# A change to a kernel

A Trainium2 kernel in raw Bass. Each change is traced through the code before it is run; then its result is given, and at the end why.

## The inputs

From the reference program:

~~~python
kernel_name = 'mk_decoder_preln_d1_seqx_r4_f8b758'
~~~

The reference program's inputs, by name, type and shape:

~~~text
x: float32 [16, 128, 256]
ctx_512: float32 [16, 128, 128]
L0_attn_w_qkv: float32 [3072, 256]
L0_attn_w_proj: float32 [256, 1024]
L0_attn_b_proj: float32 [256]
L0_xattn_Wq: float32 [256, 1024]
L0_xattn_Wk: float32 [128, 1024]
L0_xattn_Wv: float32 [128, 1024]
L0_xattn_Wo: float32 [1024, 256]
L0_xattn_bo: float32 [256]
L0_ffn_wi_w: float32 [1024, 256]
L0_ffn_wo_w: float32 [256, 1024]
L0_ffn_lora_As: float32 [8, 16, 256]
L0_ffn_lora_Bs: float32 [8, 1024, 16]
L0_ffn_top_k_indices: int32 [2]
L0_ffn_top_k_values: float32 [2]
~~~

## The kernel

This version passes the check below. Parts that the changes do not touch are left out, as marked.

~~~python
import numpy as np
import concourse.bass as bass
from concourse import mybir
from concourse.alu_op_type import AluOpType as ALU
F32 = mybir.dt.float32
F32R = mybir.dt.float32r
BF16 = mybir.dt.bfloat16
I16 = mybir.dt.int16
I32 = mybir.dt.int32
ACT = mybir.ActivationFunctionType
AX = mybir.AxisListType.X
P = 128
B, NT, D = 16, 128, 256
H, DH = 16, 64
E = H * DH
F = 1024
CTX = 128
RANK = 16
GB = 4
G = B // GB
TOK = GB * NT
KD = D // P
NP = H // 2
NF = F // P
FIX = 4096.0
GROW = 1.0 + 2.0 ** -22
LOW = -(8.0 * FIX - 1.0)
EPS = 1e-5
def sbuf_map(nc):
    state = {"at": (nc.sbuf_base + 63) // 64 * 64}
    def place(name, shape, dtype, at=None):
        nbytes = int(np.prod(shape[1:])) * mybir.dt.size(dtype)
        nbytes = (nbytes + 31) // 32 * 32
        if at is None:
            at = state["at"]
            state["at"] = at + nbytes
        return nc.alloc_sbuf_tensor_at(name, list(shape), dtype, offset=at), at, at + nbytes
    return place, state
def block_index(s):
    return 4 * s if s < 4 else 16 + 2 * (s - 4)
BLOCKS = block_index(8)
def build(nc, x, ctxT, wqk, wv, wp, b_proj, wB, bo, wiT, wdT, lora_AT, lora_BT, top_i, top_v, out):
    place, mem = sbuf_map(nc)
    def sb(name, shape, dtype, at=None):
        return place(name, shape, dtype, at)[0]
    x_sb = sb("x_sb", [P, B, D], F32)
    region_a = mem["at"]
    wqk_hi = sb("wqk_hi", [P, NP, KD, 2, P], F32R)
    wqk_lo, wqk_at, _ = place("wqk_lo", [P, NP, KD, 2, P], F32R)
    wv_hi = sb("wv_hi", [P, 2, KD, 512], F32R)
    wv_lo, wv_at, _ = place("wv_lo", [P, 2, KD, 512], F32R)
    region_p = mem["at"]
    wp_hi = sb("wp_hi", [P, NP, D], F32R)
    wp_lo, wp_at, _ = place("wp_lo", [P, NP, D], F32R)
    region_b = mem["at"]
    wB_hi = sb("wB_hi", [P, 6, E], F32R)
    wB_lo, wB_at, _ = place("wB_lo", [P, 6, E], F32R)
# ... lines 58 to 61 left out
    raw_b = sb("raw_b", [P, E], F32)
# ... lines 63 to 97 left out
    lora_sign = sb("lora_sign", [96, 2], F32)
    top_sb = sb("top_sb", [P, 2], F32)
    wi_hi, _, nxt = place("wi_hi", [P, KD, F], F32R, at=region_a)
    wi_lo, wi_at, nxt = place("wi_lo", [P, KD, F], F32R, at=nxt)
    wd_hi, _, nxt = place("wd_hi", [P, NF, D], F32R, at=nxt)
    wd_lo, wd_at, nxt = place("wd_lo", [P, NF, D], F32R, at=nxt)
    p_f, _, nxt = place("p_f", [P, 8, NT], F32, at=nxt)
    cT_raw, _, nxt = place("cT_raw", [P, TOK], F32, at=nxt)
    cT_hi, _, nxt = place("cT_hi", [P, TOK], F32R, at=nxt)
    cT_lo, _, nxt = place("cT_lo", [P, TOK], F32R, at=nxt)
    idx_sb, _, nxt = place("idx_sb", [1, 2], I32, at=nxt)
    assert nxt <= region_p
    wi_raw = sb("wi_raw", [P, KD, F], F32, at=wi_at)
    wd_raw = sb("wd_raw", [P, NF, D], F32, at=wd_at)
    lb1T, _, nxt = place("lb1T", [96, F], F32R, at=region_p)
    lb2T, _, nxt = place("lb2T", [96, F], F32R, at=nxt)
    laT_hi, _, nxt = place("laT_hi", [P, KD, P], F32R, at=nxt)
    laT_lo, _, nxt = place("laT_lo", [P, KD, P], F32R, at=nxt)
    lb_raw, _, nxt = place("lb_raw", [96, F], F32, at=nxt)
    la_raw, _, nxt = place("la_raw", [P, KD, 2 * RANK], F32, at=nxt)
    assert nxt <= region_b
    hid0, _, nxt = place("hid0", [P, 2, TOK], F32, at=region_b)
    relu1, _, nxt = place("relu1", [P, TOK], F32, at=nxt)
    hid, _, nxt = place("hid", [P, TOK], F32, at=nxt)
    lowT, _, nxt = place("lowT", [96, TOK], F32R, at=nxt)
    oT2_hi, _, nxt = place("oT2_hi", [P, TOK], F32R, at=nxt)
    oT2_lo, _, nxt = place("oT2_lo", [P, TOK], F32R, at=nxt)
# ... lines 125 to 127 left out
    banks = [nc.alloc_psum_tensor(f"bank{i}", [P, 512], F32) for i in range(8)]
    y_ps = banks[0:2]
    proj_ps = banks[2:4]
    s_ps = banks[4:6]
    t_ps = banks[6]
    o_ps = banks[7]
    one_ps = banks[2]
    pT_ps = (banks[3], banks[6])
    low_ps = banks[2]
    up_ps = banks[4:8]
    def sem(name):
        return nc.alloc_semaphore(name)
    ld_x = [sem(f"ld_x{g}") for g in range(G)]
    ld_qk = [sem(f"ld_qk{s}") for s in range(NP)]
    ld_v = [sem(f"ld_v{h}") for h in range(2)]
    lh_qk = [sem(f"lh_qk{s}") for s in range(NP)]
    lh_v = [sem(f"lh_v{h}") for h in range(2)]
    lh_wp, lh_wB, lh_wi, lh_wd = (sem(n) for n in ("lh_wp", "lh_wB", "lh_wi", "lh_wd"))
    ld_wp, ld_b, ld_bb, ld_top, out_done = (sem(n) for n in ("ld_wp", "ld_b", "ld_bb", "ld_top", "out_done"))
    ld_wB, ld_ctx, ld_idx = sem("ld_wB"), sem("ld_ctx"), sem("ld_idx")
    ld_wi, ld_wd, ld_la, ld_lb = (sem(n) for n in ("ld_wi", "ld_wd", "ld_la", "ld_lb"))
    w0_lo, w_lo, wB_done, g_tick = sem("w0_lo"), sem("w_lo"), sem("wB_done"), sem("g_tick")
    b_chi, b_clo, b_blk, b_q, b_k, b_v = (
        sem(n) for n in ("b_chi", "b_clo", "b_blk", "b_q", "b_k", "b_v"))
    b_S, b_mx, b_nm, b_e, b_rs, b_p, b_T = (sem(n) for n in ("b_S", "b_mx", "b_nm", "b_e", "b_rs", "b_p", "b_T"))
    b_pT, b_av, b_ohi, b_olo, b_pj = (sem(n) for n in ("b_pT", "b_av", "b_ohi", "b_olo", "b_pj"))
    b_z, b_x = sem("b_z"), sem("b_x")
    g_la, g_lb, cw_lo = sem("g_la"), sem("g_lb"), sem("cw_lo")
    c_t, c_thi, c_tlo, c_u, c_u2 = (sem(n) for n in ("c_t", "c_thi", "c_tlo", "c_u", "c_u2"))
    c_g0, c_r1, c_g, c_ghi, c_glo, c_dn, c_x = (sem(n) for n in ("c_g0", "c_r1", "c_g", "c_ghi", "c_glo", "c_dn", "c_x"))
    g_const, g_rstd, g_pow = sem("g_const"), sem("g_rstd"), sem("g_pow")
# ... lines 159 to 162 left out
    a_S, a_ssgn, a_si, a_clip, a_e = (sem(n) for n in ("a_S", "a_ssgn", "a_si", "a_clip", "a_e"))
    a_rs, a_rsc, a_p, a_T, a_aT = (sem(n) for n in ("a_rs", "a_rsc", "a_p", "a_T", "a_aT"))
    a_av, a_osgn, a_oi, a_ohi, a_olo, a_pj = (sem(n) for n in ("a_av", "a_osgn", "a_oi", "a_ohi", "a_olo", "a_pj"))
    a_z, a_zn, a_zi, a_zf, a_x = (sem(n) for n in ("a_z", "a_zn", "a_zi", "a_zf", "a_x"))
    def wait(eng, s, value):
        if isinstance(value, int) and value <= 0:
            return
        eng.wait_ge(s, value)
    V_LOW = (1, 4)
    QK_LOW = (0, 2, 3, 5, 8, 9, 10, 11)
    WP_LOW = (6, 7)
    def low_part(n):
        if n in V_LOW:
            h = V_LOW.index(n)
            return wv_raw[:, h, :, :], wv_hi[:, h, :, :], wv_lo[:, h, :, :], ld_v[h], lh_v[h]
        if n in WP_LOW:
            part = slice(4 * WP_LOW.index(n), 4 * WP_LOW.index(n) + 4)
            return wp_raw[:, part, :], wp_hi[:, part, :], wp_lo[:, part, :], ld_wp, lh_wp
        s = QK_LOW.index(n)
        return (*(w[:, s, :, :, :].rearrange("p k a c -> p k (a c)") for w in (wqk_raw, wqk_hi, wqk_lo)), ld_qk[s], lh_qk[s])
    wq_hi, wq_lo = ([w[:, i, :] for i in range(KD)] for w in (wB_hi, wB_lo))
    wk_hi, wk_lo = wB_hi[:, 2, :], wB_lo[:, 2, :]
    wvB_hi, wvB_lo = wB_hi[:, 3, :], wB_lo[:, 3, :]
    wo_hi, wo_lo = (w[:, 4:6, :].rearrange("p a (t d) -> p (a t) d", d=D) for w in (wB_hi, wB_lo))
    with nc.Block() as block:
        @block.sync
        def _(sp):
            def load_x(g):
                sp.dma_start(x_sb[:, g * GB:(g + 1) * GB, :],
                             x[g * GB:(g + 1) * GB].rearrange("b p d -> p b d")).then_inc(ld_x[g], 16)
            load_x(0)
            for s in range(2, NP):
                sp.dma_start(wqk_raw[:, s, :, :, :], wqk[:, s, :, :, :]).then_inc(ld_qk[s], 16)
                if s == 2:
                    sp.dma_start(wv_raw[:, 1, :, :], wv[:, 1, :, :]).then_inc(ld_v[1], 16)
                if s == 3:
                    sp.dma_start(wp_raw[:, :, :], wp).then_inc(ld_wp, 16)
            sp.dma_start(bias_a[:, :], b_proj.partition_broadcast(P)).then_inc(ld_b, 16)
            for g in range(1, G):
                load_x(g)
            sp.dma_start(bias_b[:, :], bo.partition_broadcast(P)).then_inc(ld_bb, 16)
            sp.dma_start(top_sb[:, :], top_v.partition_broadcast(P)).then_inc(ld_top, 16)
            sp.dma_start(wB_raw[:, :, :], wB).then_inc(ld_wB, 16)
            sp.wait_ge(a_blk, BLOCKS * G)
            sp.dma_start(idx_sb[:, :], top_i.rearrange("(a k) -> a k", a=1)).then_inc(ld_idx, 16)
            for g in range(G):
                wait(sp, b_clo, g)
                sp.dma_start(cT_raw[:, :], ctxT[:, g * TOK:(g + 1) * TOK]).then_inc(ld_ctx, 16)
                if g == 0:
                    sp.dma_start(wi_raw[:, :, :], wiT).then_inc(ld_wi, 16)
                    sp.dma_start(wd_raw[:, :, :], wdT).then_inc(ld_wd, 16)
                    sp.wait_ge(a_pj, NP * G)
                    sp.wait_ge(ld_idx, 16)
                    for k in range(2):
                        expert = sp.value_load(idx_sb[0:1, k:k + 1], min_val=0, max_val=lora_AT.shape[0] - 1)
                        sp.dma_start(la_raw[:, :, k * RANK:(k + 1) * RANK],
                                     lora_AT[bass.ds(expert, 1), :, :, :].rearrange("a p k r -> p (a k) r")).then_inc(ld_la, 16)
                        for j in range(3):
                            at = 32 * j + k * RANK
                            sp.dma_start(lb_raw[at:at + RANK, :],
                                         lora_BT[bass.ds(expert, 1), :, :].rearrange("a r f -> (a r) f")).then_inc(ld_lb, 16)
            for n in range(2 * G):
                sp.wait_ge(c_x, n + 1)
                sp.dma_start(out[2 * n:2 * n + 2].rearrange("b p d -> p b d"),
                             x_sb[:, 2 * n:2 * n + 2, :]).then_inc(out_done, 16)
            sp.wait_ge(out_done, 16 * 2 * G)
        @block.gpsimd
        def _(pool):
            def load_high(n):
                if n in V_LOW:
                    h = V_LOW.index(n)
                    nc.gpsimd.dma_start(wv_hi[:, h, :, :], wv[:, h, :, :]).then_inc(lh_v[h], 16)
                elif n == WP_LOW[0]:
                    nc.gpsimd.dma_start(wp_hi[:, :, :], wp).then_inc(lh_wp, 16)
                elif n in QK_LOW:
                    s = QK_LOW.index(n)
                    nc.gpsimd.dma_start(wqk_hi[:, s, :, :, :], wqk[:, s, :, :, :]).then_inc(lh_qk[s], 16)
            def make_low(n):
                raw, hi, lo, raw_in, hi_in = low_part(n)
                pool.wait_ge(raw_in, 16)
                pool.wait_ge(hi_in, 16)
                nc.gpsimd.tensor_tensor(lo, raw, hi.bitcast(F32), ALU.subtract).then_inc(w_lo, 1)
            for n in range(3):
                load_high(n)
            nc.gpsimd.memset(ident[:, :], 0.0).then_inc(g_const, 1)
            nc.gpsimd.memset(mhalf[:, :], -0.5).then_inc(g_const, 1)
            nc.gpsimd.memset(growth[:, :], FIX * GROW).then_inc(g_const, 1)
            nc.gpsimd.memset(units[:, 0:G, :], FIX * GROW).then_inc(g_const, 1)
            nc.gpsimd.memset(units[:, G:G + 1, :], 1.0).then_inc(g_const, 1)
            pool.wait_ge(g_const, 5)
            nc.gpsimd.affine_select(out=ident[:, :], in_=ident[:, :], compare_op=ALU.not_equal, fill=1.0,
                                    base=0, pattern=[[-1, P]], channel_multiplier=1).then_inc(g_const, 1)
            load_high(3)
            def inv_std(n, scaled=False):
                wait(pool, ln_mv, n + 1)
                nc.gpsimd.sem_inc(g_tick, 1)
                nc.gpsimd.tensor_scalar(veps[:, :], mv[:, :, 1], EPS, None, ALU.add).then_inc(g_veps, 1)
                wait(pool, g_veps, n + 1)
                i = nc.gpsimd.tensor_tensor(rstd[:, :], veps[:, :], mhalf[:, :], ALU.pow)
                if scaled:
                    i.then_inc(g_pow, 1)
                    wait(pool, g_pow, n + 1)
                    i = nc.gpsimd.tensor_tensor(rstd[:, :], rstd[:, :],
                                                units[:, bass.ds(n, 1), :].rearrange("p a b -> p (a b)"), ALU.mult)
                i.then_inc(g_rstd, 1)
            def a_weights(n):
                wait(pool, a_rs, n + 1)
                nc.gpsimd.tensor_tensor(rsc[:, :], rsum[:, :], growth[:, :], ALU.mult).then_inc(a_rsc, 1)
                wait(pool, a_T, n)
                wait(pool, a_rsc, n + 1)
                nc.gpsimd.sem_inc(g_tick, 1)
                for t in range(8):
                    i = nc.gpsimd.tensor_scalar(p_int[:, t, :], e_sb[:, t, :], rsc[:, t:t + 1], -0.5,
                                                ALU.mult, ALU.add)
                i.then_inc(a_p, 1)
            def a_add_rows(g, j):
                wait(pool, a_zf, 2 * (g - 1) + j + 1)
                nc.gpsimd.sem_inc(g_tick, 1)
                xx = x_sb[:, bass.ds((g - 1) * GB + 2 * j, 2), :].rearrange("p a d -> p (a d)")
                nc.gpsimd.tensor_tensor(xx, xx, raw_b[:, j * TOK:(j + 1) * TOK], ALU.add).then_inc(a_x, 1)
            def a_slot(g, s, first=False):
                if not (first and s == 0):
                    a_weights(NP * g + s - 1)
                if not first and s in (5, 7):
                    a_add_rows(g, (s - 5) // 2)
                if s == 2:
                    inv_std(g + 1, scaled=True)
                if not first and s in (3, 6):
                    chunk = 2 * (g - 1) + (s - 3) // 3
                    raw, hi, lo = (w[:, bass.ds(chunk, 1), :].rearrange("p a e -> p (a e)") for w in (wB_raw, wB_hi, wB_lo))
                    nc.gpsimd.tensor_tensor(lo, raw, hi.bitcast(F32), ALU.subtract).then_inc(wB_done, 1)
            inv_std(0, scaled=True)
            make_low(1)
            make_low(2)
            nc.gpsimd.sem_inc(a_x, 2)
            for s in range(NP):
                a_slot(0, s, first=True)
                for n in ((4, 5), (6, 7, 8), (9, 10, 11), (), (), (), (), ())[s]:
                    load_high(n)
                for n in ((3,), (4, 5), (6, 7), (8,), (9,), (10,), (11,), ())[s]:
                    make_low(n)
                if s == 3:
                    nc.gpsimd.dma_start(wB_hi[:, :, :], wB).then_inc(lh_wB, 16)
            pool.wait_ge(ld_wB, 16)
            pool.wait_ge(lh_wB, 16)
            with pool.Fori(1, G) as g:
                for s in range(NP):
                    a_slot(g, s)
            a_weights(NP * G - 1)
            def b_weights(n):
                wait(pool, b_rs, n + 1)
                wait(pool, b_T, n)
                nc.gpsimd.sem_inc(g_tick, 1)
                for t in range(8):
                    i = nc.gpsimd.tensor_scalar(p_f[:, t, :], e_sb[:, t, :], rsum[:, t:t + 1], 0.0, ALU.mult, ALU.add)
                i.then_inc(b_p, 1)
            def b_slot(g, s, first=False):
                if first and s in (5, 7):
                    a_add_rows(G, (s - 5) // 2)
                if not (first and s == 0):
                    b_weights(NP * g + s - 1)
                if s == 4:
                    inv_std(G + g + 1)
            for s in range(NP):
                b_slot(0, s, first=True)
                if s == 0:
                    nc.gpsimd.dma_start(wi_hi[:, :, :], wiT).then_inc(lh_wi, 16)
                    nc.gpsimd.dma_start(wd_hi[:, :, :], wdT).then_inc(lh_wd, 16)
                if s in (2, 3):
                    if s == 2:
                        pool.wait_ge(ld_wi, 16)
                        pool.wait_ge(lh_wi, 16)
                    nc.gpsimd.tensor_tensor(wi_lo[:, s - 2, :], wi_raw[:, s - 2, :], wi_hi[:, s - 2, :].bitcast(F32),
                                            ALU.subtract).then_inc(cw_lo, 1)
                if s in (4, 6):
                    if s == 4:
                        pool.wait_ge(ld_wd, 16)
                        pool.wait_ge(lh_wd, 16)
                    half = slice(0, 4) if s == 4 else slice(4, 8)
                    nc.gpsimd.tensor_tensor(wd_lo[:, half, :], wd_raw[:, half, :], wd_hi[:, half, :].bitcast(F32),
                                            ALU.subtract).then_inc(cw_lo, 1)
                if s == 5:
                    pool.wait_ge(ld_la, 32)
                    for j in range(4):
                        i = nc.gpsimd.tensor_copy(laT_hi[:, :, 32 * j:32 * j + 32], la_raw[:, :, :])
                    i.then_inc(g_la, 1)
                    pool.wait_ge(g_la, 1)
                    for j in range(4):
                        i = nc.gpsimd.tensor_tensor(laT_lo[:, :, 32 * j:32 * j + 32], la_raw[:, :, :],
                                                    laT_hi[:, :, 32 * j:32 * j + 32].bitcast(F32), ALU.subtract)
                    i.then_inc(cw_lo, 1)
                if s == 7:
                    pool.wait_ge(ld_lb, 16 * 6)
                    nc.gpsimd.memset(lora_sign[:, 0:1], 0.0)
                    nc.gpsimd.memset(lora_sign[:, 1:2], 1.0).then_inc(g_lb, 1)
                    pool.wait_ge(g_lb, 1)
                    for j in range(3):
                        nc.gpsimd.memset(lora_sign[32 * j:32 * j + RANK, 0:1], 1.0)
                        i = nc.gpsimd.memset(lora_sign[32 * j:32 * j + RANK, 1:2], -1.0)
                    i.then_inc(g_lb, 1)
                    for k, lbT in enumerate((lb1T, lb2T)):
                        pool.wait_ge(g_lb, 2 + 3 * k)
                        nc.gpsimd.tensor_scalar(raw_b[0:96, :], lb_raw[:, :], lora_sign[:, k:k + 1], 0.0, ALU.mult,
                                                ALU.add).then_inc(g_lb, 1)
                        pool.wait_ge(g_lb, 3 + 3 * k)
                        nc.gpsimd.tensor_copy(lbT[:, :], raw_b[0:96, :]).then_inc(g_lb, 1)
                        pool.wait_ge(g_lb, 4 + 3 * k)
                        nc.gpsimd.tensor_tensor(lbT[64:96, :], raw_b[64:96, :], lbT[64:96, :].bitcast(F32),
                                                ALU.subtract).then_inc(g_lb, 1)
                        pool.wait_ge(g_lb, 5 + 3 * k)
            with pool.Fori(1, G) as g:
                for s in range(NP):
                    b_slot(g, s)
            b_weights(NP * G - 1)
            pool.wait_ge(b_z, 2 * G)
            pool.wait_ge(b_x, 2 * G - 2)
            nc.gpsimd.sem_inc(g_tick, 1)
            for j in range(2):
                xx = x_sb[:, (G - 1) * GB + 2 * j:(G - 1) * GB + 2 * j + 2, :].rearrange("p a d -> p (a d)")
                nc.gpsimd.tensor_tensor(xx, xx, near0[:, j, :], ALU.add).then_inc(b_x, 1)
            for g in range(G):
                inv_std(2 * G + g + 1)
        @block.tensor
        def _(pe):
            def split3(out_, w_pair, m_pair, first, last, **kw):
                (wh, wl), (mh, ml) = w_pair, m_pair
                pe.matmul(out_, wl, mh, start=first, stop=False, **kw)
                pe.matmul(out_, wh, ml, start=False, stop=False, **kw)
                return pe.matmul(out_, wh, mh, start=False, stop=last, **kw)
            pe.wait_ge(g_const, 6)
            def normed_T(n, prev_reads):
                wait(pe, ln_xn, n + 1)
                prev_reads()
                for kt in range(KD):
                    for b in range(GB):
                        last = pe.transpose(proj_ps[kt][:, b * P:(b + 1) * P], xn[:, b, kt * P:(kt + 1) * P],
                                            ident[:, :])
                    last.then_inc(ln_T, 1)
            def a_block(g, m, weights, moving_tokens, b=None):
                if m < 2:
                    wait(pe, ln_lo, 2 * g + 2)
# ... lines 404 to 415 left out
            def a_transpose(n):
                wait(pe, a_p, n + 1)
                wait(pe, a_aT, n)
                for t in range(8):
                    last = pe.transpose(t_ps[:, t * 64:(t + 1) * 64].bitcast(BF16),
                                        p_int[:, t, :].bitcast(BF16), ident_b[:, :])
                last.then_inc(a_T, 1)
            def a_attend(n, p, v_count):
                wait(pe, a_aT, n + 1)
                wait(pe, a_fx, v_count)
                wait(pe, a_oi, n)
                for b in range(GB):
                    for hh in range(2):
                        h0 = (2 * p + hh) * DH
                        last = pe.matmul(o_ps[hh * DH:(hh + 1) * DH, b * P:(b + 1) * P], v_sb[:, b, h0:h0 + DH],
                                         aT_sb[:, GB * hh + b, :], start=True, stop=True)
                last.then_inc(a_av, 1)
            def project_out(n, p, ready, done, weights, y_free, batches=range(GB)):
                wait(pe, ready, n + 1)
                if p == 0:
                    wait(pe, *y_free)
                for b in batches:
                    first = p == 0 and b % 2 == 0
                    last = split3(y_ps[b // 2][:, (b % 2) * D:(b % 2 + 1) * D],
                                  [t[:, b * P:(b + 1) * P] for t in (oT_hi, oT_lo)],
                                  [w[:, p, :] for w in weights], first, p == NP - 1, skip_group_check=True)
                if GB - 1 in batches:
                    last.then_inc(done, 1)
            def a_scores(n, s, blk):
                wait(pe, a_fx, blk)
                wait(pe, a_si, 2 * n)
                for b in range(GB):
                    for hh in range(2):
                        last = pe.matmul(s_ps[hh][:, b * P:(b + 1) * P],
                                         q_sb[hh * DH:(hh + 1) * DH, s % 2, b * P:(b + 1) * P],
                                         k_sb[hh * DH:(hh + 1) * DH, s % 2, b * P:(b + 1) * P],
                                         start=True, stop=True)
                        if b == GB - 1:
                            last.then_inc(a_S, 1)
            def a_slot(g, s, first=False):
                n = NP * g + s
                base = block_index(s)
                if first and s > 0:
                    wait(pe, w_lo, QK_LOW[s])
                for i in range(2):
                    a_block(g, base + i, [w[:, s, :, i, :] for w in (wqk_hi, wqk_lo)], True)
                lag2 = not (first and s < 2)
                if lag2:
                    a_transpose(n - 2)
                if first and s == 3:
                    wait(pe, w_lo, WP_LOW[1])
                if not (first and s < 3):
                    project_out(n - 3, (s - 3) % NP, a_olo, a_pj, (wp_hi, wp_lo), (a_z, 2 * g))
                if s == NP - 1:
                    normed_T(g + 1, lambda: wait(pe, a_ri, BLOCKS * (g + 1)))
                if lag2:
                    p = (s - 2) % NP
                    gg = g if s >= 2 else g - 1
                    a_attend(n - 2, p, BLOCKS * gg + (block_index(1) + 4 if p < 4 else block_index(3) + 4))
                if first and s in (0, 2):
                    wait(pe, w_lo, V_LOW[s // 2])
                if s < 4:
                    for i in range(2):
                        j = 2 * s + i
                        a_block(g, base + 2 + i, [w[:, j // 4, :, :] for w in (wv_hi, wv_lo)], False, j % 4)
                a_scores(n, s, BLOCKS * g + base + 2)
# ... lines 482 to 520 left out
            def b_transpose(n):
                wait(pe, b_p, n + 1)
                if isinstance(n, int) and n == 0:
                    wait(pe, a_aT, NP * G)
                wait(pe, b_pT, n)
                for hh in range(2):
                    for b in range(GB):
                        last = pe.transpose(pT_ps[hh][:, b * P:(b + 1) * P], p_f[:, GB * hh + b, :], ident[:, :])
                last.then_inc(b_T, 1)
            def b_attend(n, p, v_count):
                wait(pe, b_pT, n + 1)
                wait(pe, b_v, v_count)
                if isinstance(n, int) and n == 0:
                    wait(pe, a_oi, NP * G)
                wait(pe, b_olo, n)
                for b in range(GB):
                    for hh in range(2):
                        h0 = (2 * p + hh) * DH
                        last = pe.matmul(o_ps[hh * DH:(hh + 1) * DH, b * P:(b + 1) * P], v_sb[:, b, h0:h0 + DH],
                                         aT_sb[:, GB * hh + b, :], start=True, stop=True)
                last.then_inc(b_av, 1)
# ... lines 542 to 555 left out
            def b_slot(g, s, first=False, drain=False):
                n = NP * g + s
                lag2 = not (first and s < 2) and not (drain and s >= 2)
                def transposes():
                    if first and s < 2:
                        a_transpose(NP * G + s - 2)
                    if lag2:
                        if s == 0:
                            wait(pe, ln_lo, 2 * (G + g) + 2)
                        b_transpose(n - 2)
                def project(batches=range(GB)):
                    if first and s < 3:
                        project_out(NP * G + s - 3, NP + s - 3, a_olo, a_pj, (wp_hi, wp_lo), None, batches)
                    else:
                        project_out(n - 3, (s - 3) % NP, b_olo, b_pj, (wo_hi, wo_lo),
                                    (a_z, 2 * G) if first else (b_z, 2 * g), batches)
                def attend():
                    if first and s < 2:
                        a_attend(NP * G + s - 2, NP + s - 2, BLOCKS * (G - 1) + block_index(3) + 4)
                    if lag2:
                        p = (s - 2) % NP
                        gg = g if s >= 2 else g - 1
                        b_attend(n - 2, p, 8 * gg + (4 if p < 4 else 8))
                if drain:
                    transposes()
                    project()
                    attend()
                elif first and s == 0:
                    project((0, 1))
                    transposes()
                    b_block(g, s, "q")
                    project((2, 3))
                    b_block(g, s, "v", 0)
                    attend()
                    b_block(g, s, "k")
                elif s == 0:
                    transposes()
                    b_block(g, s, "q")
                    project((0, 1))
                    b_block(g, s, "v", 0)
                    project((2, 3))
                    b_block(g, s, "k")
                    attend()
                else:
                    b_block(g, s, "q")
                    transposes()
                    if s < 4:
                        b_block(g, s, "v", 0)
                    project()
                    b_block(g, s, "k")
                    attend()
                if not drain:
                    if s < 4:
                        b_block(g, s, "v", 1)
                    if s == NP - 1:
                        def free():
                            wait(pe, b_k, n + 1)
                            wait(pe, b_pT, n - 1)
                        normed_T(G + g + 1, free)
                    b_scores(g, n, s)
# ... lines 616 to 622 left out
            def c_slot(g, s, first=False, drain=False):
                n = NF * g + s
                def up():
                    wait(pe, c_r1, n - 3)
                    u = up_ps[s % 4]
                    for kt in range(KD):
                        split3(u[:, :], [w[:, kt, s * P:(s + 1) * P] for w in (wi_hi, wi_lo)],
                               [t[:, kt, :] for t in (xnT_hi, xnT_lo)], kt == 0, False)
                    wait(pe, c_tlo, g + 1)
                    pe.matmul(u[:, :], lb1T[:, s * P:(s + 1) * P], lowT[:, :], start=False, stop=True).then_inc(c_u, 1)
                if not drain and s > 0:
                    up()
# ... lines 635 to 654 left out
                if s == 0 and not drain:
                    wait(pe, ln_lo, 2 * (2 * G + g) + 2)
                    if first:
                        pe.wait_ge(cw_lo, 5)
                        pe.wait_ge(g_lb, 8)
                        pe.wait_ge(b_e, NP * G)
                    for kt in range(KD):
# ... lines 662 to 673 left out
                    c_slot(g, s)
            for s in range(3):
                c_slot(G, s, drain=True)
        @block.scalar
        def _(act):
            for s in range(2):
                nc.scalar.dma_start(wqk_raw[:, s, :, :, :], wqk[:, s, :, :, :]).then_inc(ld_qk[s], 16)
                if s == 0:
                    nc.scalar.dma_start(wv_raw[:, 0, :, :], wv[:, 0, :, :]).then_inc(ld_v[0], 16)
            def xnT_high(n):
                for kt in range(KD):
                    wait(act, ln_T, 2 * n + kt + 1)
                    nc.scalar.copy(xnT_hi[:, kt, :], proj_ps[kt][:, :]).then_inc(ln_hi, 1)
            def sign_of(g, m):
                wait(act, a_blk, BLOCKS * g + m + 1)
                wait(act, a_ri, BLOCKS * g + m - 1)
                nc.scalar.activation(sgn[:, m % 2, :], proj_ps[m % 2][:, :], ACT.Sign).then_inc(a_sgn, 1)
            def a_weightsT(n):
                wait(act, a_T, n + 1)
                wait(act, a_av, n)
                nc.scalar.activation(aT_sb[:, :, :].rearrange("p a t -> p (a t)"), t_ps[:, :].bitcast(I16),
                                     ACT.Copy, scale=GROW / FIX).then_inc(a_aT, 1)
            def a_exp(n, i):
                if i == 0:
                    wait(act, a_p, n)
                    wait(act, a_rs, n)
                wait(act, a_clip, 2 * n + 1 + i)
                for j in range(4):
                    t = 4 * i + j
                    last = nc.scalar.activation(e_sb[:, t, :], si[:, i, j * P:(j + 1) * P], ACT.Exp,
                                                scale=1.0 / FIX, accum_out=sums[:, t:t + 1])
                last.then_inc(a_e, 1)
            def a_out_sign(n):
                wait(act, a_av, n + 1)
                wait(act, a_oi, n)
                nc.scalar.activation(o_sgn[:, :], o_ps[:, :], ACT.Sign).then_inc(a_osgn, 1)
            def a_slot(g, s, first=False):
                n = NP * g + s
                base = block_index(s)
                sign_of(g, base)
                sign_of(g, base + 1)
                lag2 = not (first and s < 2)
                if lag2:
                    a_weightsT(n - 2)
                if not (first and s == 0):
                    a_exp(n - 1, 0)
                    if s == NP - 1:
                        xnT_high(g + 1)
                    a_exp(n - 1, 1)
                if lag2:
                    a_out_sign(n - 2)
                if s < 4:
                    sign_of(g, base + 2)
                    sign_of(g, base + 3)
                for i in range(2):
                    wait(act, a_S, 2 * n + i + 1)
                    wait(act, a_si, 2 * n + i - 1)
                    nc.scalar.activation(s_sgn[:, i, :], s_ps[i][:, :], ACT.Sign).then_inc(a_ssgn, 1)
# ... lines 732 to 737 left out
            def b_slot(g, s, first=False, drain=False):
                n = NP * g + s
                lag2 = not (first and s < 2) and not (drain and s >= 2)
                if not drain:
                    if s == 0:
                        wait(act, ld_ctx, 16 * (g + 1))
                        wait(act, b_blk, BLOCKS * g)
                        nc.scalar.copy(cT_hi[:, :], cT_raw[:, :]).then_inc(b_chi, 1)
                    if first and s == 0:
                        a_weightsT(NP * G - 2)
                    wait(act, b_S, 2 * n - 2)
                    wait(act, b_blk, BLOCKS * g + block_index(s) + 1)
                    if first and s < 2:
                        wait(act, a_S, 2 * (NP * G + s) - 2)
                    nc.scalar.copy(q_sb[:, s % 2, :], one_ps[:, :]).then_inc(b_q, 1)
                if first and s == 1:
                    a_weightsT(NP * G - 1)
                if first and s == 0:
                    a_exp(NP * G - 1, 0)
                    a_exp(NP * G - 1, 1)
                if (not (first and s == 0)) and not (drain and s >= 1):
                    if first and s == 1:
                        wait(act, a_p, NP * G)
                    wait(act, b_p, n - 1)
                    wait(act, b_rs, n - 1)
                    for hh in range(2):
                        wait(act, b_nm, 2 * n - 1 + hh)
                        for t in range(GB * hh, GB * hh + GB):
                            last = nc.scalar.activation(e_sb[:, t, :], s_ps[hh][:, (t % 4) * P:(t % 4 + 1) * P], ACT.Exp,
                                                        bias=neg_max[:, t:t + 1], scale=DH ** -0.5,
                                                        accum_out=sums[:, t:t + 1])
                    last.then_inc(b_e, 1)
                if first and s < 2:
                    a_out_sign(NP * G + s - 2)
                if lag2:
                    wait(act, b_av, n - 1)
                    if first and s == 2:
                        wait(act, a_pj, NP * G)
                    wait(act, b_pj, n - 2)
                    nc.scalar.copy(oT_hi[:, :], o_ps[:, :]).then_inc(b_ohi, 1)
                if s == NP - 1:
                    xnT_high(G + g + 1)
# ... lines 780 to 786 left out
            def c_slot(g, s, first=False, drain=False):
# ... lines 788 to 795 left out
                if s == 0 and not drain:
                    wait(act, c_t, g + 1)
                    nc.scalar.copy(lowT[:, :], low_ps[0:96, :]).then_inc(c_thi, 1)
                if not (first and s < 1) and not (drain and s >= 1):
                    wait(act, c_g, n)
                    if first and s == 1:
                        wait(act, b_pj, NP * G)
                    wait(act, c_dn, n - 2)
                    nc.scalar.copy(tile_hi[p % 2][:, :], hid[:, :]).then_inc(c_ghi, 1)
            for s in range(NF):
                c_slot(0, s, first=True)
# ... lines 807 to 811 left out
        def _(dve):
            V = nc.vector
            def norm_stats(n, g, batches=range(GB)):
                for b in batches:
                    i = V.bn_stats(bn_st[:, b, :], x_sb[:, bass.ds(g * GB + b, 1), :].rearrange("p a d -> p (a d)"))
                if GB - 1 in batches:
                    i.then_inc(ln_bn, 1)
            def add_rows(gp, j, z, done):
                xx = x_sb[:, bass.ds(gp * GB + 2 * j, 2), :].rearrange("p a d -> p (a d)")
                V.tensor_tensor(xx, xx, z, ALU.add).then_inc(done, 1)
            def norm_moments():
                for b in range(GB):
                    i = V.bn_aggr(mv[:, b, :], bn_st[:, b, :])
                i.then_inc(ln_mv, 1)
            def norm_apply(n, g, T_count, batches=range(GB)):
                wait(dve, T_count[0], T_count[1])
                wait(dve, g_rstd, n + 1)
                for b in batches:
                    i = V.tensor_scalar(xn[:, b, :], x_sb[:, bass.ds(g * GB + b, 1), :].rearrange("p a d -> p (a d)"),
                                        mv[:, b, 0:1], rstd[:, b:b + 1], ALU.subtract, ALU.mult)
                if GB - 1 in batches:
                    i.then_inc(ln_xn, 1)
            dve.wait_ge(ld_x[0], 16)
            norm_stats(0, 0)
            dve.wait_ge(ln_bn, 1)
            norm_moments()
            raw, hi, lo, raw_in, hi_in = low_part(0)
            dve.wait_ge(raw_in, 16)
            dve.wait_ge(hi_in, 16)
            V.tensor_tensor(lo, raw, hi.bitcast(F32), ALU.subtract).then_inc(w0_lo, 1)
            norm_apply(0, 0, (ln_T, 0))
            dve.wait_ge(g_const, 6)
            V.tensor_copy(ident_b[:, :], ident[:, :]).then_inc(idb, 1)
            def xnT_low(n):
                for kt in range(KD):
                    wait(dve, ln_hi, 2 * n + kt + 1)
                    V.tensor_tensor(xnT_lo[:, kt, :], proj_ps[kt][:, :], xnT_hi[:, kt, :].bitcast(F32),
                                    ALU.subtract).then_inc(ln_lo, 1)
            def fix_blocks(g, m, dsts, scales):
                for i in range(2):
                    wait(dve, a_sgn, BLOCKS * g + m + i + 1)
                    wait(dve, a_fx, BLOCKS * g + m + i - 1)
                    V.scalar_tensor_tensor(ri[:, i, :], sgn[:, i, :], -0.5, proj_ps[i][:, :],
                                           ALU.mult, ALU.add).then_inc(a_ri, 1)
                for i in range(2):
                    wait(dve, a_ri, BLOCKS * g + m + i + 1)
                    V.tensor_scalar(dsts[i], ri[:, i, :], LOW, scales[i], ALU.max, ALU.mult).then_inc(a_fx, 1)
            def qk(g, s, n):
                wait(dve, a_S, 2 * n - 2)
                m = block_index(s)
                fix_blocks(g, m, (q_sb[:, s % 2, :], k_sb[:, s % 2, :]), (GROW / (FIX * DH ** 0.5), 1.0))
            def a_out(n):
                wait(dve, a_osgn, n + 1)
                wait(dve, a_olo, n)
                V.scalar_tensor_tensor(oi[:, :], o_sgn[:, :], -0.5, o_ps[:, :], ALU.mult, ALU.add).then_inc(a_oi, 1)
                wait(dve, a_oi, n + 1)
                wait(dve, a_pj, n)
                V.tensor_scalar(oT_hi[:, :], oi[:, :], 1.0, None, ALU.mult).then_inc(a_ohi, 1)
                wait(dve, a_ohi, n + 1)
                V.tensor_tensor(oT_lo[:, :], oi[:, :], oT_hi[:, :].bitcast(F32), ALU.subtract).then_inc(a_olo, 1)
            def a_recip(n):
                wait(dve, a_e, 2 * n + 2)
                wait(dve, a_p, n)
                V.reciprocal(rsum[:, :], sums[:, :]).then_inc(a_rs, 1)
            def y_out(g):
                wait(dve, a_pj, NP * g)
                wait(dve, a_x, 2 * g)
                bias = bias_a[:, :].rearrange("p (a d) -> p a d", a=1).broadcast_to([P, 2, D])
                for j in range(2):
                    V.tensor_tensor(raw_b[:, j * TOK:(j + 1) * TOK].rearrange("p (a d) -> p a d", a=2),
                                    y_ps[j][:, :].rearrange("p (a d) -> p a d", a=2), bias, ALU.add).then_inc(a_z, 1)
            def fix_y(g, j, part):
                z, near = raw_b[:, j * TOK:(j + 1) * TOK], near0[:, j, :]
                count = 2 * (g - 1) + j + 1
                if part == 0:
                    wait(dve, a_z, count)
                    V.tensor_scalar(near, z, 0.5, -0.5, ALU.min, ALU.max).then_inc(a_zn, 1)
                    wait(dve, a_zn, count)
                    wait(dve, a_zf, count - 1)
                    V.scalar_tensor_tensor(zi[:, :], z, GROW, near, ALU.mult, ALU.subtract).then_inc(a_zi, 1)
                else:
                    wait(dve, a_zi, count)
                    V.tensor_scalar(z, zi[:, :], LOW, 1.0 / FIX, ALU.max, ALU.mult).then_inc(a_zf, 1)
            def between_groups(g, s, first):
                if s == 1:
                    norm_stats(g + 1, (g + 1) % G)
                if s == 2:
                    norm_moments()
                if not first:
                    for slot, j, part in ((3, 0, 0), (4, 0, 1), (6, 1, 0), (7, 1, 1)):
                        if s == slot:
                            fix_y(g, j, part)
                if s in (4, 5):
                    norm_apply(g + 1, (g + 1) % G, (ln_T, 2 * g + 2), (0, 1) if s == 4 else (2, 3))
            def a_slot(g, s, first=False):
                n = NP * g + s
                base = block_index(s)
                if s == 2:
                    wait(dve, ln_bn, g + 2)
                qk(g, s, n)
                if first and s == 1:
                    dve.wait_ge(ld_b, 16)
                    for loaded in ld_x[1:]:
                        dve.wait_ge(loaded, 16)
                    V.tensor_scalar(bias_a[:, :], bias_a[:, :], FIX, None, ALU.mult).then_inc(idb, 1)
                between_groups(g, s, first)
                if s == NP - 1:
                    xnT_low(g + 1)
                if not (first and s == 0):
                    a_recip(n - 1)
                if not (first and s < 2):
                    a_out(n - 2)
                if s < 4:
                    if s == 0 and not first:
                        wait(dve, a_av, NP * g - 4)
                    if s == 2:
                        wait(dve, a_av, NP * g)
                    fix_blocks(g, base + 2, [v_sb[:, j % 4, 512 * (j // 4):512 * (j // 4) + 512]
                                             for j in (2 * s, 2 * s + 1)], (1.0, 1.0))
                if s == 2 and not first:
                    y_out(g)
                for i in range(2):
                    wait(dve, a_ssgn, 2 * n + i + 1)
                    V.scalar_tensor_tensor(si[:, i, :], s_sgn[:, i, :], -0.5, s_ps[i][:, :], ALU.mult,
                                           ALU.add).then_inc(a_si, 1)
                for i in range(2):
                    wait(dve, a_si, 2 * n + i + 1)
                    V.tensor_scalar(si[:, i, :], si[:, i, :], LOW, None, ALU.max).then_inc(a_clip, 1)
            xnT_low(0)
            for s in range(NP):
# ... lines 942 to 946 left out
            def b_v_rows(g, s, i):
                j = 2 * s + i
                wait(dve, b_blk, BLOCKS * g + block_index(s) + 2 + 2 * i)
                V.tensor_copy(v_sb[:, j % 4, 512 * (j // 4):512 * (j // 4) + 512], one_ps[:, :]).then_inc(b_v, 1)
            def b_k_rows(g, s):
                n = NP * g + s
                if isinstance(n, int) and n < 2:
                    wait(dve, a_S, 2 * (NP * G + s) - 2)
                wait(dve, b_S, 2 * n - 2)
                wait(dve, b_blk, BLOCKS * g + block_index(s) + (3 if s < 4 else 2))
                V.tensor_copy(k_sb[:, s % 2, :], one_ps[:, :]).then_inc(b_k, 1)
# ... lines 958 to 1084 left out
            def c_expert0(g, s, n):
                wait(dve, c_u, n + 1)
                wait(dve, c_g, n - 1)
                V.tensor_scalar(hid0[:, s % 2, :], up_ps[s % 4][:, :], 0.0, top_sb[:, 0:1], ALU.max,
                                ALU.mult).then_inc(c_g0, 1)
# ... lines 1090 to 1096 left out
INPUTS = ["x", "ctx_512", "L0_attn_w_qkv", "L0_attn_w_proj", "L0_attn_b_proj", "L0_xattn_Wq", "L0_xattn_Wk",
          "L0_xattn_Wv", "L0_xattn_Wo", "L0_xattn_bo", "L0_ffn_wi_w", "L0_ffn_wo_w", "L0_ffn_lora_As",
          "L0_ffn_lora_Bs", "L0_ffn_top_k_indices", "L0_ffn_top_k_values"]
def kernel(**inputs):
# ... lines 1101 to 1124 left out
    for name, a in laid_out.items():
        a = np.ascontiguousarray(a)
        arrays[f"in_{name}"] = a
        args.append(nc.dram_tensor(f"in_{name}", a.shape, mybir.dt.from_np(a.dtype), kind="ExternalInput").ap())
    out = nc.dram_tensor("out", (B, NT, D), F32, kind="ExternalOutput").ap()
# ... lines 1130 to 1133 left out
~~~

## The check

Each version is built for the chip and then run in the instruction-level simulator with its race detector on. The run must end, and the outputs must be finite and agree with the reference within bounds. A version can fail by a data race, a semaphore race, a deadlock, NaN or inf, wrong values, a read of memory that it has not written, or a refusal by the build. The simulator fills memory that was never written with NaN and refuses most reads of bytes that still belong to an earlier tile.

## Change 1, to the kernel above

~~~diff
--- before.py
+++ after.py
@@ -137,16 +137,17 @@
     up_ps = banks[4:8]
     def sem(name):
         return nc.alloc_semaphore(name)
-    ld_x = [sem(f"ld_x{g}") for g in range(G)]
+    ld_x = [None] + [sem(f"ld_x{g}") for g in range(1, G)]
+    ld_x0 = [sem(f"ld_x0_{b}") for b in range(GB)]
     ld_qk = [sem(f"ld_qk{s}") for s in range(NP)]
     ld_v = [sem(f"ld_v{h}") for h in range(2)]
-    lh_qk = [sem(f"lh_qk{s}") for s in range(NP)]
-    lh_v = [sem(f"lh_v{h}") for h in range(2)]
+    lh_qk = [None] + [sem(f"lh_qk{s}") for s in range(1, NP)]
+    lh_v = [None, sem("lh_v1")]
     lh_wp, lh_wB, lh_wi, lh_wd = (sem(n) for n in ("lh_wp", "lh_wB", "lh_wi", "lh_wd"))
     ld_wp, ld_b, ld_bb, ld_top, out_done = (sem(n) for n in ("ld_wp", "ld_b", "ld_bb", "ld_top", "out_done"))
     ld_wB, ld_ctx, ld_idx = sem("ld_wB"), sem("ld_ctx"), sem("ld_idx")
     ld_wi, ld_wd, ld_la, ld_lb = (sem(n) for n in ("ld_wi", "ld_wd", "ld_la", "ld_lb"))
-    w0_lo, w_lo, wB_done, g_tick = sem("w0_lo"), sem("w_lo"), sem("wB_done"), sem("g_tick")
+    w0_hi, w0_lo, w_lo, wB_done, g_tick = sem("w0_hi"), sem("w0_lo"), sem("w_lo"), sem("wB_done"), sem("g_tick")
     b_chi, b_clo, b_blk, b_q, b_k, b_v = (
         sem(n) for n in ("b_chi", "b_clo", "b_blk", "b_q", "b_k", "b_v"))
     b_S, b_mx, b_nm, b_e, b_rs, b_p, b_T = (sem(n) for n in ("b_S", "b_mx", "b_nm", "b_e", "b_rs", "b_p", "b_T"))
@@ -169,8 +170,8 @@
             return
         eng.wait_ge(s, value)
     V_LOW = (1, 4)
-    QK_LOW = (0, 2, 3, 5, 8, 9, 10, 11)
-    WP_LOW = (6, 7)
+    QK_LOW = (0, 2, 3, 5, 6, 9, 10, 11)
+    WP_LOW = (7, 8)
     def low_part(n):
         if n in V_LOW:
             h = V_LOW.index(n)
@@ -190,7 +191,8 @@
             def load_x(g):
                 sp.dma_start(x_sb[:, g * GB:(g + 1) * GB, :],
                              x[g * GB:(g + 1) * GB].rearrange("b p d -> p b d")).then_inc(ld_x[g], 16)
-            load_x(0)
+            for b in range(GB):
+                sp.dma_start(x_sb[:, b, :], x[b]).then_inc(ld_x0[b], 16)
             for s in range(2, NP):
                 sp.dma_start(wqk_raw[:, s, :, :, :], wqk[:, s, :, :, :]).then_inc(ld_qk[s], 16)
                 if s == 2:
@@ -239,11 +241,13 @@
                     nc.gpsimd.dma_start(wqk_hi[:, s, :, :, :], wqk[:, s, :, :, :]).then_inc(lh_qk[s], 16)
             def make_low(n):
                 raw, hi, lo, raw_in, hi_in = low_part(n)
-                pool.wait_ge(raw_in, 16)
-                pool.wait_ge(hi_in, 16)
+                if n == V_LOW[0]:
+                    pool.wait_ge(w0_hi, 2)
+                else:
+                    pool.wait_ge(raw_in, 16)
+                    pool.wait_ge(hi_in, 16)
                 nc.gpsimd.tensor_tensor(lo, raw, hi.bitcast(F32), ALU.subtract).then_inc(w_lo, 1)
-            for n in range(3):
-                load_high(n)
+            load_high(2)
             nc.gpsimd.memset(ident[:, :], 0.0).then_inc(g_const, 1)
             nc.gpsimd.memset(mhalf[:, :], -0.5).then_inc(g_const, 1)
             nc.gpsimd.memset(growth[:, :], FIX * GROW).then_inc(g_const, 1)
@@ -252,7 +256,8 @@
             pool.wait_ge(g_const, 5)
             nc.gpsimd.affine_select(out=ident[:, :], in_=ident[:, :], compare_op=ALU.not_equal, fill=1.0,
                                     base=0, pattern=[[-1, P]], channel_multiplier=1).then_inc(g_const, 1)
-            load_high(3)
+            for n in (3, 4, 5, 6):
+                load_high(n)
             def inv_std(n, scaled=False):
                 wait(pool, ln_mv, n + 1)
                 nc.gpsimd.sem_inc(g_tick, 1)
@@ -292,14 +297,18 @@
                     raw, hi, lo = (w[:, bass.ds(chunk, 1), :].rearrange("p a e -> p (a e)") for w in (wB_raw, wB_hi, wB_lo))
                     nc.gpsimd.tensor_tensor(lo, raw, hi.bitcast(F32), ALU.subtract).then_inc(wB_done, 1)
             inv_std(0, scaled=True)
-            make_low(1)
-            make_low(2)
+            for n in (1, 2):
+                make_low(n)
+            for n in (7, 9):
+                load_high(n)
+            for n in (3, 4, 5):
+                make_low(n)
             nc.gpsimd.sem_inc(a_x, 2)
             for s in range(NP):
                 a_slot(0, s, first=True)
-                for n in ((4, 5), (6, 7, 8), (9, 10, 11), (), (), (), (), ())[s]:
+                for n in ((10, 11), (), (), (), (), (), (), ())[s]:
                     load_high(n)
-                for n in ((3,), (4, 5), (6, 7), (8,), (9,), (10,), (11,), ())[s]:
+                for n in ((6, 7, 8), (9,), (10,), (11,), (), (), (), ())[s]:
                     make_low(n)
                 if s == 3:
                     nc.gpsimd.dma_start(wB_hi[:, :, :], wB).then_inc(lh_wB, 16)
@@ -328,17 +337,25 @@
                 if s == 0:
                     nc.gpsimd.dma_start(wi_hi[:, :, :], wiT).then_inc(lh_wi, 16)
                     nc.gpsimd.dma_start(wd_hi[:, :, :], wdT).then_inc(lh_wd, 16)
-                if s in (2, 3):
-                    if s == 2:
+                if s in (1, 2):
+                    if s == 1:
                         pool.wait_ge(ld_wi, 16)
                         pool.wait_ge(lh_wi, 16)
-                    nc.gpsimd.tensor_tensor(wi_lo[:, s - 2, :], wi_raw[:, s - 2, :], wi_hi[:, s - 2, :].bitcast(F32),
+                    nc.gpsimd.tensor_tensor(wi_lo[:, s - 1, :], wi_raw[:, s - 1, :], wi_hi[:, s - 1, :].bitcast(F32),
                                             ALU.subtract).then_inc(cw_lo, 1)
-                if s in (4, 6):
-                    if s == 4:
+                if s in (3, 4):
+                    if s == 3:
                         pool.wait_ge(ld_wd, 16)
                         pool.wait_ge(lh_wd, 16)
-                    half = slice(0, 4) if s == 4 else slice(4, 8)
+                        nc.gpsimd.memset(lora_sign[:, 0:1], 0.0)
+                        nc.gpsimd.memset(lora_sign[:, 1:2], 1.0).then_inc(g_lb, 1)
+                        pool.wait_ge(g_lb, 1)
+                        for j in range(3):
+                            nc.gpsimd.memset(lora_sign[32 * j:32 * j + RANK, 0:1], -1.0)
+                            i = nc.gpsimd.memset(lora_sign[32 * j:32 * j + RANK, 1:2], -1.0)
+                        i.then_inc(g_lb, 1)
+                        pool.wait_ge(g_lb, 2)
+                    half = slice(0, 4) if s == 3 else slice(4, 8)
                     nc.gpsimd.tensor_tensor(wd_lo[:, half, :], wd_raw[:, half, :], wd_hi[:, half, :].bitcast(F32),
                                             ALU.subtract).then_inc(cw_lo, 1)
                 if s == 5:
@@ -351,25 +368,20 @@
                         i = nc.gpsimd.tensor_tensor(laT_lo[:, :, 32 * j:32 * j + 32], la_raw[:, :, :],
                                                     laT_hi[:, :, 32 * j:32 * j + 32].bitcast(F32), ALU.subtract)
                     i.then_inc(cw_lo, 1)
-                if s == 7:
-                    pool.wait_ge(ld_lb, 16 * 6)
-                    nc.gpsimd.memset(lora_sign[:, 0:1], 0.0)
-                    nc.gpsimd.memset(lora_sign[:, 1:2], 1.0).then_inc(g_lb, 1)
-                    pool.wait_ge(g_lb, 1)
-                    for j in range(3):
-                        nc.gpsimd.memset(lora_sign[32 * j:32 * j + RANK, 0:1], 1.0)
-                        i = nc.gpsimd.memset(lora_sign[32 * j:32 * j + RANK, 1:2], -1.0)
-                    i.then_inc(g_lb, 1)
-                    for k, lbT in enumerate((lb1T, lb2T)):
-                        pool.wait_ge(g_lb, 2 + 3 * k)
-                        nc.gpsimd.tensor_scalar(raw_b[0:96, :], lb_raw[:, :], lora_sign[:, k:k + 1], 0.0, ALU.mult,
-                                                ALU.add).then_inc(g_lb, 1)
-                        pool.wait_ge(g_lb, 3 + 3 * k)
-                        nc.gpsimd.tensor_copy(lbT[:, :], raw_b[0:96, :]).then_inc(g_lb, 1)
-                        pool.wait_ge(g_lb, 4 + 3 * k)
-                        nc.gpsimd.tensor_tensor(lbT[64:96, :], raw_b[64:96, :], lbT[64:96, :].bitcast(F32),
-                                                ALU.subtract).then_inc(g_lb, 1)
-                        pool.wait_ge(g_lb, 5 + 3 * k)
+                if s in (6, 7):
+                    k = s - 6
+                    lbT = (lb2T, lb1T)[k]
+                    if k == 0:
+                        pool.wait_ge(ld_lb, 16 * 6)
+                    pool.wait_ge(g_lb, 2 + 3 * k)
+                    nc.gpsimd.tensor_scalar(lb_raw[:, :], lb_raw[:, :], lora_sign[:, 1 - k:2 - k], 0.0, ALU.mult,
+                                            ALU.add).then_inc(g_lb, 1)
+                    pool.wait_ge(g_lb, 3 + 3 * k)
+                    nc.gpsimd.tensor_copy(lbT[:, :], lb_raw[:, :]).then_inc(g_lb, 1)
+                    pool.wait_ge(g_lb, 4 + 3 * k)
+                    nc.gpsimd.tensor_tensor(lbT[64:96, :], lb_raw[64:96, :], lbT[64:96, :].bitcast(F32),
+                                            ALU.subtract).then_inc(g_lb, 1)
+                    pool.wait_ge(g_lb, 5 + 3 * k)
             with pool.Fori(1, G) as g:
                 for s in range(NP):
                     b_slot(g, s)
@@ -680,6 +692,10 @@
                 nc.scalar.dma_start(wqk_raw[:, s, :, :, :], wqk[:, s, :, :, :]).then_inc(ld_qk[s], 16)
                 if s == 0:
                     nc.scalar.dma_start(wv_raw[:, 0, :, :], wv[:, 0, :, :]).then_inc(ld_v[0], 16)
+            for count, n in enumerate((QK_LOW[0], V_LOW[0])):
+                raw, hi, _, raw_in, _ = low_part(n)
+                act.wait_ge(raw_in, 16)
+                nc.scalar.copy(hi, raw).then_inc(w0_hi, 1)
             def xnT_high(n):
                 for kt in range(KD):
                     wait(act, ln_T, 2 * n + kt + 1)
@@ -831,13 +847,13 @@
                                         mv[:, b, 0:1], rstd[:, b:b + 1], ALU.subtract, ALU.mult)
                 if GB - 1 in batches:
                     i.then_inc(ln_xn, 1)
-            dve.wait_ge(ld_x[0], 16)
-            norm_stats(0, 0)
+            for b in range(GB):
+                dve.wait_ge(ld_x0[b], 16)
+                norm_stats(0, 0, (b,))
             dve.wait_ge(ln_bn, 1)
             norm_moments()
-            raw, hi, lo, raw_in, hi_in = low_part(0)
-            dve.wait_ge(raw_in, 16)
-            dve.wait_ge(hi_in, 16)
+            raw, hi, lo, _, _ = low_part(0)
+            dve.wait_ge(w0_hi, 1)
             V.tensor_tensor(lo, raw, hi.bitcast(F32), ALU.subtract).then_inc(w0_lo, 1)
             norm_apply(0, 0, (ln_T, 0))
             dve.wait_ge(g_const, 6)
~~~

### Trace

1. The diff, hunk by hunk.
 - Semaphores: `ld_x[0]`, `lh_qk[0]` and `lh_v[0]` become None. New are `ld_x0` (four) and `w0_hi`.
 - `QK_LOW` becomes (0,2,3,5,6,9,10,11) and `WP_LOW` becomes (7,8).
 - SP: group 0 of `x_sb` is loaded by four DMAs, one per batch.
 - Pool: `make_low(1)` waits `w0_hi` 2. `load_high` and `make_low` calls move.
 - Pool, phase b: `wi_lo` moves to s 1,2 and `wd_lo` to s 3,4. The `lora_sign` memsets move to s 3, with -1.0 in column 0.
 - Pool, s 6,7: `lb2T` is built first, then `lb1T`, in place in `lb_raw` instead of `raw_b`.
 - ACT: two new copies write `wqk_hi` slot 0 and `wv_hi` half 0.
 - DVE: per-batch waits and statistics; low part 0 waits `w0_hi` 1.

2. None entries. Does anything still use them? `load_x(g)` now runs only for `range(1, G)`, and DVE waits on `ld_x[1:]`. `load_high` is called with 2; 3,4,5,6; 7,9; 10,11. For n=4, `V_LOW.index(4)`=1 gives `lh_v[1]`, which exists. `low_part(0)` and `low_part(1)` return None only in fields that are then unused: ACT and DVE discard them, and `make_low(1)` takes the `n == V_LOW[0]` branch. Two semaphores are added net, to roughly 120, against the 256 on the core, of which some are reserved.

3. The x load. `x_sb[:, b, :]` is [128,256] and `x[b]` is [NT,D]=[128,256]. Each DMA has its own semaphore, waited at 16, before `norm_stats(0, 0, (b,))`. `ln_bn` is incremented only where `GB - 1 in batches`, that is at b=3, so it is 1 as before and the later count `g + 2` holds. Are `bn_stats` 0 to 2 complete when `ln_bn` is 1? The Trainium skill's PSUM page calls the Vector queue strict FIFO, and the increment sits on the last of the four. `norm_apply` and later readers of `x_sb` follow DVE's four waits, or semaphores that derive from them.

4. The ACT copies. ACT issues qk0, v0 and qk1 DMAs, then waits `ld_qk[0]` and `ld_v[0]` at 16. Both DMAs are issued ahead of these waits, with no condition, so ACT cannot block itself. `nc.scalar.copy(hi, raw)` takes F32 in SBUF to F32R in SBUF, the same form as `cT_hi` from `cT_raw`. Shapes are [128,2,256] for n=0 and [128,2,512] for n=1, equal on both sides. The former writer was a casting DMA; the value is still the rounded F32R, and the low part is computed from that same `hi`, so hi+lo reproduces raw.

5. Ordering of low part 0. The low tile lies over the raw tile (raw views of these weights share the lo address, as the printed `wi_raw` case shows; the lines for wqk are left out). DVE waits `w0_hi` 1, the completion of the first copy, which itself followed `ld_qk[0]`. So the raw DMA, ACT's read of raw and ACT's write of hi all precede DVE's subtract. Could the second copy supply the 1? Both increments come from one strict FIFO engine in order, so no. Pool's `make_low(1)` waits 2, after `ld_v[0]` and the second copy.

6. PE's view of the new hi writer. PE's wait on `w0_lo` is in lines left out. For v half 0, `wait(pe, w_lo, V_LOW[0])` = 1 follows `make_low(1)`, which follows `w0_hi` 2. The `w0_lo` increment follows `w0_hi` 1 in the same way.

7. Low-part numbering against counts. New map: 1 v0, 2 qk1, 3 qk2, 4 v1, 5 qk3, 6 qk4, 7 and 8 wp, 9 qk5, 10 qk6, 11 qk7. `make_low` order is 1,2 | 3,4,5 | s0: 6,7,8 | s1: 9 | s2: 10 | s3: 11. It is gap-free, so `w_lo`>=n means part n is made. PE waits `QK_LOW[s]` = 2,3,5,6,9,10,11 for s=1..7, V 1 and 4, and `WP_LOW[1]`=8 at s=3. Each names its own data. `load_high(7)` fills all of `wp_hi`, and part 8 waits the same `lh_wp`. Every high load precedes its `make_low` in Pool order: 6 and 7 before s 0, 9 before s 1, 10 and 11 issued at s 0.

8. Could the earlier waits deadlock? `make_low(3..5)` waits `ld_qk[2]`, `ld_v[1]`, `ld_qk[3]`; SP issues all of these, and `ld_wp` too, without a wait. `sem_inc(a_x, 2)` now follows these, and its printed user is `y_out` for g>=1. Pool at s 1 needs `a_rs` 1, which depends on PE slots 0 and 1, needing `w_lo` up to 2: already made. PE slot 7 needs 11, made at Pool s 3 behind `a_weights(2)`, which needs at most slots up to 3 and `w_lo` 8.

9. Phase b, wi and wd. At s 1 Pool waits `ld_wi` and `lh_wi`. SP issues wi and wd after `a_blk` BLOCKS*G and `b_clo` 0, neither of which needs Pool's b slot. `s - 1` indices are 0 and 1; halves are 0:4 at s 3 and 4:8 at s 4. `cw_lo` totals 2+2+1=5, which is PE's wait. The addresses were already overwritten by the loads, so the earlier subtracts touch no bytes not already claimed.

10. The sign -1.0 in column 0: is it wrong? Column 1 is -1 on expert-0 rows and +1 on expert-1 rows. Column 0 is -1 and 0. At s 6, k=0: `lbT`=lb2T, column slice `1:2`, so `lb_raw` becomes (-B0, B1). At s 7, k=1: lb1T, slice `0:1`, giving (-1·-B0, 0) = (B0, 0). The old code produced lb1T=(B0,0) and lb2T=(-B0,B1). The results are equal, and sign changes are exact. Rows 64:96 get `lb_raw` minus the rounded value, as before.

11. Waits in that chain. `g_lb`: memsets 1, 2; k=0 gives 3,4,5; k=1 waits 5 first and gives 6,7,8. Thus the in-place scaling at k=1 follows the k=0 subtract's read of `lb_raw`. PE's `g_lb` 8 is reached. The final value is kept for any unseen waiter. `lora_sign` is complete at `g_lb` 2, before `scalar` use. It has its own allocation, unlike the region overlays.

12. `ld_lb` is waited at 96 = 2 experts × 3 × 16, the full total, at s 6. Those DMAs cover 32j+16k for all 96 rows. SP issues them after `a_pj` NP*G, which PE reaches in b slots 0 to 2; Pool by s 6 has supplied what those need. The same `a_pj` frees wp, so lb2T over `region_p` is safe. Leaving `raw_b` only removes a writer; `a_add_rows(G, 1)` at s 7 still reads it after `a_zf`.

13. Weighing. No fault emerges. The riskiest new accesses are the in-place `lb_raw` scaling, closed by `pool.wait_ge(g_lb, 2 + 3 * k)` and the paired -1.0 sign, and ACT's hi write, closed by `dve.wait_ge(w0_hi, 1)` and `pool.wait_ge(w0_hi, 2)`. What remains open is any left-out line naming a removed semaphore. The forecast is that the version passes.

Verdict before the run: it passes the check (chance of passing: 91 in 100).

### Result

The version passed the check. It also gave the right result on a Trainium2 chip.

## Why change 1 passed

A near version failed with a data race:

~~~text
RaceCondition: Serialization hazard (Pool instruction with Q7 core 0 writing SBUF partitions 32-47 then Pool instruction with Q7 core 2 writing SBUF partitions 32-47): the earlier instruction is Pool instruction #381 and engine Pool is only synchronized with Pool instructions through #377 when the current instruction issues; two Q7 cores both reading, or both writing, the same 16 SBUF partitions at the same time can corrupt data and hang the Pool engine (seen on trn2 hardware). Make the Pool engine wait for the earlier instruction's completion before it issues the current one.
Earlier instruction:
[cut]
~~~

From that version to this one:

~~~diff
--- before.py
+++ after.py
@@ -352,7 +352,8 @@
                         pool.wait_ge(g_lb, 1)
                         for j in range(3):
-                            nc.gpsimd.memset(lora_sign[32 * j:32 * j + RANK, 0:1], 1.0)
+                            nc.gpsimd.memset(lora_sign[32 * j:32 * j + RANK, 0:1], -1.0)
                             i = nc.gpsimd.memset(lora_sign[32 * j:32 * j + RANK, 1:2], -1.0)
                         i.then_inc(g_lb, 1)
+                        pool.wait_ge(g_lb, 2)
                     half = slice(0, 4) if s == 3 else slice(4, 8)
                     nc.gpsimd.tensor_tensor(wd_lo[:, half, :], wd_raw[:, half, :], wd_hi[:, half, :].bitcast(F32),
@@ -370,14 +371,14 @@
                 if s in (6, 7):
                     k = s - 6
-                    lbT = (lb1T, lb2T)[k]
+                    lbT = (lb2T, lb1T)[k]
                     if k == 0:
                         pool.wait_ge(ld_lb, 16 * 6)
                     pool.wait_ge(g_lb, 2 + 3 * k)
-                    nc.gpsimd.tensor_scalar(raw_b[0:96, :], lb_raw[:, :], lora_sign[:, k:k + 1], 0.0, ALU.mult,
+                    nc.gpsimd.tensor_scalar(lb_raw[:, :], lb_raw[:, :], lora_sign[:, 1 - k:2 - k], 0.0, ALU.mult,
                                             ALU.add).then_inc(g_lb, 1)
                     pool.wait_ge(g_lb, 3 + 3 * k)
-                    nc.gpsimd.tensor_copy(lbT[:, :], raw_b[0:96, :]).then_inc(g_lb, 1)
+                    nc.gpsimd.tensor_copy(lbT[:, :], lb_raw[:, :]).then_inc(g_lb, 1)
                     pool.wait_ge(g_lb, 4 + 3 * k)
-                    nc.gpsimd.tensor_tensor(lbT[64:96, :], raw_b[64:96, :], lbT[64:96, :].bitcast(F32),
+                    nc.gpsimd.tensor_tensor(lbT[64:96, :], lb_raw[64:96, :], lbT[64:96, :].bitcast(F32),
                                             ALU.subtract).then_inc(g_lb, 1)
                     pool.wait_ge(g_lb, 5 + 3 * k)
~~~

The easiest break is at s 3 of Pool's phase b, where the `lora_sign` memsets now stand directly ahead of the `wd_lo` subtract. `memset(lora_sign[32 * j:32 * j + RANK, ...])` with j=1 starts at partition 32, so Q7 core 0 writes 32-47. The subtract starts at partition 0 over all 128, so core 2 writes 32-47. The tiles differ, but the message's rule concerns cores on the same 16 partitions, not bytes. It requires Pool to wait for the earlier instruction's completion.

The near version lacked `pool.wait_ge(g_lb, 2)` there. Its #381 is likely the second j=1 memset and #377 likely the memset behind `g_lb` 1. The later instruction is cut. By the code it is the subtract: only the j=1 memsets put core 0 on 32-47, and the subtract is the first Pool instruction after them that puts core 2 there. The added wait holds the subtract until the last memset completes. In the kernel before the change, the memsets stood at s 7 and `pool.wait_ge(g_lb, 2 + 3 * k)` with k=0 followed them.

By the code, the near version also wrote `raw_b[0:96, :]` at s 6, before `a_add_rows(G, 1)` at s 7 uses its second half. That damage is not run. Scaling inside `lb_raw` avoids it: lb2T first gives (-B0, B1), then column 0 gives (B0, 0), with `g_lb` waits 3, 4 and 5 between.

The trace in hindsight. The forecast was right, but the trace never looked at the main risk. Steps 1 to 12 state nothing false that bears on the result. Step 13 is wrong in its weighing: it names the `lb_raw` scaling and ACT's hi write as the riskiest accesses and only left-out lines as open, while the order of the memsets and the subtract at s 3 was also unexamined. Steps 10 to 12 closed the reversed order, the signs, the `g_lb` counts 3 to 8 and the move away from `raw_b`. Step 11 tied `g_lb` 2 only to `lora_sign` "before `scalar` use". Neither it nor step 9 asked which Q7 cores the partition-32 memsets and the following `wd_lo` subtract use, which is the hazard the added wait closes. Steps 5 and 6 leaned on left-out lines for the raw overlay and PE's `w0_lo` wait. The pass settles the doubt of step 13 that a left-out line might name a removed semaphore.

To carry over. When Pool instructions that start at a nonzero partition are moved next to a full-partition Pool instruction, count each one's Q7 cores from its own start partition and find a completion wait between them, even where the tiles differ. When scratch work moves earlier, check who still reads the scratch tile.
